# A change to a kernel

A Trainium2 kernel in raw Bass. Each change is traced through the code before it is run; then its result is given, and at the end why.

## The inputs

From the reference program:

~~~python
kernel_name = 'mk_conv_seq_d4_conv_nhwc256_r2_38a86e'
~~~

The reference program's inputs, by name, type and shape:

~~~text
x: float32 [64, 32, 32, 128]
L0_conv_w1: float32 [256, 256]
L0_conv_b1: float32 [256]
L0_conv_w2: float32 [256]
L0_conv_b2: float32 []
L0_conv_w_y: float32 [128]
L1_conv_Wq: float32 [128, 16]
L1_conv_bq: float32 [16]
L1_conv_Wk: float32 [128, 16]
L1_conv_bk: float32 [16]
L1_conv_Wv: float32 [128, 128]
L1_conv_bv: float32 [128]
L1_conv_gamma: float32 []
L2_conv_wq: float32 [128, 16]
L2_conv_bq: float32 [16]
L2_conv_wk: float32 [128, 16]
L2_conv_bk: float32 [16]
L2_conv_wv: float32 [128, 128]
L2_conv_bv: float32 [128]
L3_conv_w1: float32 [256, 256]
L3_conv_b1: float32 [256]
L3_conv_w2: float32 [256]
L3_conv_b2: float32 []
L3_conv_w_y: float32 [128]
~~~

## The kernel

This version passes the check below. Parts that the changes do not touch are left out, as marked.

~~~python
import math
from contextlib import ExitStack
import numpy as np
import concourse.bass as bass
from concourse import mybir
F32 = mybir.dt.float32
F32R = mybir.dt.float32r
ALU = mybir.AluOpType
ACT = mybir.ActivationFunctionType
AX_X = mybir.AxisListType.X
P = 128
SIDE = 32
CELLS = SIDE * SIDE
BATCH = 64
HID = 256
DQK = 16
BANK = 512
def spiral_path():
    cy = cx = SIDE // 2
    path, seen = [], set()
    def visit(ring, y, x):
        if 0 <= y < SIDE and 0 <= x < SIDE and (y, x) not in seen:
            seen.add((y, x))
            path.append((ring, y, x))
# ... lines 25 to 36 left out
LATE, OLD, NEW, STEP, EDGE = range(5)
def neighbours(y, x):
    near = ((y - 1, x), (y + 1, x), (y, x - 1), (y, x + 1))
    return [(a, b) for a, b in near if 0 <= a < SIDE and 0 <= b < SIDE]
def levels_of_cells():
    path = spiral_path()
    rank = {(y, x): n for n, (_, y, x) in enumerate(path)}
    level, ring = {}, {}
    for n, (r, y, x) in enumerate(path):
        earlier = [level[c] for c in neighbours(y, x) if rank[c] < n]
        level[y, x] = max(earlier, default=-1 if (y, x) != (0, 0) else 0) + 1
        ring[y, x] = r
    ending = {path[n][1:] for n in range(1, CELLS) if n + 1 == CELLS or path[n + 1][0] != path[n][0]}
    order = sorted(level, key=lambda c: (c in ending, level[c], ring[c]))
    return rank, level, ending, order
RANK, LEVEL, ENDING_CELLS, ORDER = levels_of_cells()
LEVELS = max(LEVEL.values()) + 1
STARTS = [sum(LEVEL[c] < lv and c not in ENDING_CELLS for c in ORDER) for lv in range(LEVELS + 1)]
OWN_LEVEL = [LEVEL[c] for c in ORDER]
CHUNK = 96
TAIL = 114
WINDOW = 452
def chunk_levels():
    first = [0, 2, 6, 8]
    for lv in range(8, TAIL):
        if STARTS[lv + 1] - STARTS[first[-1]] > CHUNK and lv > first[-1]:
            first.append(lv)
    return first + [TAIL]
CHUNKS = chunk_levels()
ENDING = len(CHUNKS) - 1
def chunk_cells(k):
    return slice(STARTS[TAIL], CELLS) if k == ENDING else slice(STARTS[CHUNKS[k]], STARTS[CHUNKS[k + 1]])
def chunk_size(k):
    return chunk_cells(k).stop - chunk_cells(k).start
# ... lines 71 to 79 left out
PLACES, ARENA = chunk_places()
PLACE = [k * CELLS + n for k in range(ENDING + 1) for n in range(chunk_size(k))]
def chunk_of_images(k, base, first, images):
    n = chunk_size(k)
    return slice(base + first * n, base + (first + images) * n)
def earlier_tenants(k):
    mine = range(PLACES[k], PLACES[k] + chunk_size(k))
    return [e for e in range(1, k) if k < ENDING and set(mine) & set(range(PLACES[e], PLACES[e] + chunk_size(e)))]
def wavefront():
    at = {c: PLACE[n] for n, c in enumerate(ORDER)}
# ... lines 90 to 135 left out
GRID, ENDS, SUMS_LATE, SUMS_OLD, SUMS_NEW, STEPS, EDGES, FIRST_READ, LAST_READ = wavefront()
def level_size(lv):
    return STARTS[lv + 1] - STARTS[lv] + (ENDS[lv] is not None)
def positive(engine, semaphore, value):
    if not isinstance(value, int) or value > 0:
        engine.wait_ge(semaphore, value)
IMAGES = 32
GROUPS = BATCH // IMAGES
HALVES = HID // P
WIDE = max(level_size(lv) for lv in range(LEVELS))
NC = ENDING + 1
LAYERS = 2
JOBS = LAYERS * BATCH
MT = CELLS // P
UNITS = 2 * MT
DEEP = 4
PROBS = 4
ROW_GROUP = P // 2
ROW_GROUPS = [slice(0, ROW_GROUP), slice(ROW_GROUP, P)]
COPIES = 3
LOW_COPY = {"q": 0, "k": 1}
TOP_ROW = 54
LN2 = math.log(2.0)
JOIN = 64
WEIGHED = 36
A, B, BOTH = range(3)
STREAMS = (A, B, BOTH)
SPAN = {A: range(JOIN), B: range(JOIN), BOTH: range(JOIN, LEVELS)}
PICTURES = {A: slice(0, IMAGES), B: slice(IMAGES, BATCH), BOTH: slice(0, BATCH)}
def count(c):
    return PICTURES[c].stop - PICTURES[c].start
def wait_loaded(engine, n, g, k, loaded, refilled, last_filled):
    if n == 0 or k not in FIRST_LOADS:
        engine.wait_ge(loaded[g][k], 16 * (n + 1))
    else:
        engine.wait_ge(refilled[g], 16 * len(FIRST_LOADS) * (IMAGES - (g == B)))
        if g == B:
            engine.wait_ge(last_filled, len(FIRST_LOADS))
def levels_done(n, c, lv):
    return n * len(SPAN[c]) + lv + 1 - SPAN[c].start
def late_count(n, c, lv):
    per = [len(SUMS_LATE[v]) for v in SPAN[c]]
    return n * sum(per) + sum(per[:lv - SPAN[c].start])
def step_turns(c, lv):
    return len(STEPS[lv]) * (2 if (c, lv) == (BOTH, JOIN) else 1)
def turn_count(n, c, lv):
    per = [len(SUMS_OLD[v]) + len(SUMS_NEW[v]) + len(EDGES[v]) + (step_turns(c, v) if v > WEIGHED else 0)
           for v in SPAN[c]]
    return n * sum(per) + sum(per[:lv - SPAN[c].start])
def streams_at(lv):
    return (A, B) if lv < JOIN else (BOTH,)
def own_parts(lv):
    n = STARTS[lv + 1] - STARTS[lv]
    return [(0, n, PLACE[STARTS[lv]])] * (n > 0) + ([(n, 1, ENDS[lv])] if ENDS[lv] is not None else [])
def columns(t, c, lv, o=0, k=None):
    n, b = level_size(lv), count(c)
    return t[:, 0:b * n].rearrange("p (b n) -> p b n", b=b)[:, :, o:o + (n if k is None else k)]
def cells(t, c, lv):
    return t[:, PICTURES[c], 0:level_size(lv)]
def first_chunks(lv, first_use):
    return [k for k in range(NC) if min(first_use[chunk_cells(k)]) == lv]
FIRST_LOADS = sorted((k for k in range(NC) if not earlier_tenants(k)),
                     key=lambda k: (min(FIRST_READ[chunk_cells(k)]), -chunk_size(k) if k else -CELLS))
KEPT = sum(chunk_size(k) for k in FIRST_LOADS if k != ENDING)
OPEN = STARTS[CHUNKS[ENDING - 1]]
def is_job(i):
    return 0 <= i < JOBS
def job_layer(i):
    return i // IMAGES % LAYERS
def job_image(i):
    return i // (LAYERS * IMAGES) * IMAGES + i % IMAGES
def half(h):
    return slice(h * BANK, (h + 1) * BANK)
def tile(m):
    return slice(m * P, (m + 1) * P)
def queries_at(g, h):
    return h if g == 0 else 1 - h
def network(nc, ctx, t):
    sb = lambda name, shape, dt=F32: ctx.enter_context(nc.sbuf_tensor(name, shape, dt))
    sem = lambda name: ctx.enter_context(nc.semaphore(name))
    psum = [ctx.enter_context(nc.psum_tensor(f"psum{n}", [P, CELLS], F32)) for n in range(4)]
    inner = [nc.dram_tensor(f"layer{n}_out", [BATCH, P, CELLS], F32, kind="Internal").ap() for n in range(3)]
    scan_weights = [[t[f"L{n}_conv_{w}"] for w in ("w1", "b1", "w2", "b2", "w_y")] for n in (0, 3)]
    heads = [[t[f"L1_conv_{w}"] for w in ("Wq", "bq", "Wk", "bk", "Wv", "bv")],
             [t[f"L2_conv_{w}"] for w in ("wq", "bq", "wk", "bk", "wv", "bv")]]
    shift_row = [nc.dram_tensor(f"shift_row{n}", [2, CELLS], F32, kind="Internal").ap() for n in range(2)]
    arena = sb("arena", [P, BATCH * ARENA])
    def chunk_block(k):
        return arena[:, chunk_of_images(k, BATCH * PLACES[k], 0, BATCH)].rearrange("p (b n) -> p b n", b=BATCH)
    def spot(c, place, w):
        k, n = divmod(place, CELLS)
        return chunk_block(k)[:, PICTURES[c], n:n + w]
    shared = [sb(f"shared{n}", [P, BATCH * WIDE]) for n in range(4)]
    near = [shared[n][:].rearrange("p (b n) -> p b n", b=BATCH) for n in range(2)]
    hidden = [shared[2 + h][:].rearrange("p (b n) -> p b n", b=BATCH) for h in range(HALVES)]
    w1_own = [sb(f"w1_own{n}", [P, HID]) for n in range(2)]
    w1_sum = [sb(f"w1_sum{n}", [P, HID]) for n in range(2)]
    b1_col = [sb(f"b1_col{n}", [P, HALVES]) for n in range(2)]
    w2_col = [sb(f"w2_col{n}", [P, HALVES]) for n in range(2)]
    w2wy = [[sb(f"w2wy{n}_{h}", [P, P]) for h in range(HALVES)] for n in range(2)]
    w2_ratio = [sb(f"w2_ratio{n}", [P, 1]) for n in range(2)]
    signs, choice = sb("signs", [P, HALVES]), sb("choice", [P, 4 + HALVES])
    wy_col = [sb(f"wy_col{n}", [P, 1]) for n in range(2)]
    b2wy = [sb(f"b2wy{n}", [P, 1]) for n in range(2)]
    x = [sb(f"x{n}", [P, CELLS]) for n in range(DEEP)]
    q = [sb(f"q{n}", [P, CELLS], F32R) for n in range(3)]
    k = [sb(f"k{n}", [P, BANK], F32R) for n in range(DEEP)]
    v = [shared[n][:, half(0)] for n in range(2)]
    v_high = [sb(f"v_high{n}", [P, BANK], F32R) for n in range(2)]
    v_low = [sb(f"v_low{n}", [P, BANK], F32R) for n in range(2)]
    probs_high = [sb(f"probs_high{n}", [P, BANK], F32R) for n in range(2)]
    probs_low = [sb(f"probs_low{n}", [P, BANK], F32R) for n in range(2)]
    probs = [shared[2 + n // 2][:, half(n % 2)] for n in range(PROBS)]
    top = [sb(f"top{n}", [P, MT]) for n in range(2)]
    total = [sb(f"total{n}", [P, MT]) for n in range(2)]
    guess = [sb(f"guess{n}", [P, MT]) for n in range(2)]
    shrink = [sb(f"shrink{n}", [P, MT]) for n in range(2)]
    ratio, excess, square, slope, log_sum = (sb(n, [P, MT]) for n in ("ratio", "excess", "square", "slope", "log_sum"))
    shift = [sb(f"shift{n}", [P, 2 * MT], F32R) for n in range(2)]
    turned = [sb(f"turned{n}", [2 * MT, P]) for n in range(2)]
    wq_rows = [sb(f"wq_rows{n}", [P, ROW_GROUP]) for n in range(LAYERS)]
# ... lines 257 to 268 left out
    mix_ps, misc_ps = psum[2][:, half(0)], psum[2][:, half(1)]
    def pre(c, lv, h):
        return psum[c if c != BOTH else 3 * (1 - lv % 2)][:, half(h)]
    def step(c, lv):
        return psum[2][:, half(c)] if c != BOTH else psum[1][:, half(lv % 2)]
# ... lines 274 to 282 left out
    weighed = [sem(f"weighed{c}") for c in (A, B)]
    heads_cleared, ident_filled, heads_in, heads_ready = (sem(n) for n in
                                                          ("heads_cleared", "ident_filled", "heads_in", "heads_ready"))
    x_in = [sem(f"x_in{n}") for n in range(DEEP)]
    out_stored = [sem(f"out_stored{n}") for n in range(DEEP)]
    k_raw, k_high, k_ready = sem("k_raw"), sem("k_high"), sem("k_ready")
    q_raw, q_high, q_ready = sem("q_raw"), sem("q_high"), sem("q_ready")
    v_raw, v_ready, v_rounded = sem("v_raw"), sem("v_ready"), sem("v_rounded")
    probs_rounded, probs_split = sem("probs_rounded"), sem("probs_split")
    rows_ready, row_max, row_summed = sem("rows_ready"), sem("row_max"), sem("row_summed")
    guess_ready, shrink_ready, log_turn, shift_ready = (sem(n) for n in
                                                        ("guess_ready", "shrink_ready", "log_turn", "shift_ready"))
    q_swapped, shift_stored, shift_placed = ([sem(f"{name}{n}") for n in range(2)]
                                             for name in ("q_swapped", "shift_stored", "shift_placed"))
    shift_rows, shift_turned = sem("shift_rows"), sem("shift_turned")
    keys_ready, probs_ready, mixed, out_ready = (sem(n) for n in ("keys_ready", "probs_ready", "mixed", "out_ready"))
    block = ctx.enter_context(nc.Block())
    HEADS_CLEARED = 4 * LAYERS + 2
    HEADS_IN = 16 * ((3 + 3 + 6 + 6 + 2) * LAYERS + 1)
    HEADS_READY = 18
    LOG_TURNS = 11
    @block.sync
    def _(sp):
        def wait_level(g, n, lv):
            c = g if lv < JOIN else BOTH
            sp.wait_ge(updated[c], levels_done(n, c, lv))
# ... lines 309 to 343 left out
        def load_first_images():
            for k in range(ENDING - 1):
                sp.wait_ge(stored[A][k], 16)
            sp.wait_ge(scan_weights_ready, 2 * (2 + HALVES))
            for i in range(DEEP):
                sp.dma_start(x[i][:, 0:OPEN], inner[0][i, :, 0:OPEN]).then_inc(x_in[i], 16)
# ... lines 350 to 371 left out
        def store_image(i):
            if is_job(i):
                sp.wait_ge(out_ready, 2 * i + 2)
                sp.dma_start(inner[job_layer(i) + 1][job_image(i), :, :], x[i % DEEP][:]
                             ).then_inc(out_stored[i % DEEP], 16)
        def swap_queries(i):
            if is_job(i):
                sp.wait_ge(q_ready, i + 1)
                for g in range(2):
                    sp.dma_start(q[i % 3][ROW_GROUPS[g], half(1)].bitcast(F32),
                                 q[i % 3][ROW_GROUPS[1 - g], half(0)].bitcast(F32)).then_inc(q_swapped[i % 2], 16)
        def store_shift(i):
            if is_job(i):
# ... lines 385 to 405 left out
        with nc.allow_non_contiguous_dma(reason="small weight columns"):
# ... lines 407 to 425 left out
            for b in range(DEEP):
                sp.wait_ge(out_stored[b], 16 * (JOBS // DEEP))
            follow(1)
            for g in range(GROUPS):
# ... lines 430 to 432 left out
    def _(pool):
        for n in range(LAYERS):
            nc.gpsimd.memset(wq_rows[n][:], 0.0).then_inc(heads_cleared, 1)
            nc.gpsimd.memset(wk_rows[n][:], 0.0).then_inc(heads_cleared, 1)
            nc.gpsimd.memset(bq_rows[n][:], 0.0).then_inc(heads_cleared, 1)
            nc.gpsimd.memset(bk_rows[n][:], 0.0).then_inc(heads_cleared, 1)
        nc.gpsimd.memset(ident[:], 0.0).then_inc(heads_cleared, 1)
        pool.wait_ge(heads_cleared, 4 * LAYERS + 1)
        nc.gpsimd.affine_select(out=ident[:], in_=ident[:], compare_op=ALU.not_equal, fill=1.0,
                                base=0, pattern=[[-1, P]], channel_multiplier=1).then_inc(heads_cleared, 1)
        def late_sums(n, c, lv):
            for g in (A, B) if c == BOTH else (c,):
                for k in first_chunks(lv, FIRST_READ):
                    wait_loaded(pool, n, g, k, loaded, refilled, last_filled)
            if lv >= 2:
                for e in STREAMS if c == BOTH else (c,):
                    if lv - 2 in SPAN[e]:
                        pool.wait_ge(pre_ready[e], levels_done(n, e, lv - 2) * HALVES)
            turn = late_count(n, c, lv)
            for o, w, s0, s1 in SUMS_LATE[lv]:
                out = near[lv % 2][:, PICTURES[c], o:o + w]
                if s0 is None:
                    pool.wait_ge(late_ready[c], turn)
                in0 = out if s0 is None else spot(c, s0, w)
                nc.gpsimd.tensor_tensor(out, in0, spot(c, s1, w), ALU.add
                                        ).then_inc(late_ready[c], 1)
                turn += 1
        def split_probs(i, u):
            if is_job(i):
                n = UNITS // 2 * i + u // 2
                pool.wait_ge(probs_rounded, n + 1)
                nc.gpsimd.tensor_tensor(probs_low[n % 2][:], probs[u % PROBS], probs_high[n % 2][:], ALU.subtract
                                        ).then_inc(probs_split, 1)
        def log_sums(i):
            if not is_job(i):
                return
            turn = LOG_TURNS * i
            pool.wait_ge(shrink_ready, i + 1)
            nc.gpsimd.tensor_tensor(ratio[:], shrink[i % 2][:], total[i % 2][:], ALU.mult).then_inc(log_turn, 1)
            pool.wait_ge(log_turn, turn + 1)
            nc.gpsimd.tensor_scalar(excess[:], ratio[:], -1.0, None, ALU.add).then_inc(log_turn, 1)
            nc.gpsimd.tensor_tensor(log_sum[:], top[i % 2][:], guess[i % 2][:], ALU.subtract).then_inc(log_turn, 1)
            pool.wait_ge(log_turn, turn + 3)
            nc.gpsimd.tensor_tensor(square[:], excess[:], excess[:], ALU.mult).then_inc(log_turn, 1)
            nc.gpsimd.tensor_scalar(slope[:], excess[:], -0.25, 1.0 / 3.0, ALU.mult, ALU.add).then_inc(log_turn, 1)
            pool.wait_ge(log_turn, turn + 5)
            nc.gpsimd.tensor_tensor(slope[:], slope[:], excess[:], ALU.mult).then_inc(log_turn, 1)
        def shift_values(i):
            if not is_job(i):
                return
            turn = LOG_TURNS * i + 6
            high, low = shift[i % 2][:, 0:MT], shift[i % 2][:, MT:2 * MT]
            pool.wait_ge(log_turn, turn)
            nc.gpsimd.tensor_scalar(slope[:], slope[:], -0.5, None, ALU.add).then_inc(log_turn, 1)
            nc.gpsimd.tensor_tensor(log_sum[:], log_sum[:], excess[:], ALU.subtract).then_inc(log_turn, 1)
            pool.wait_ge(log_turn, turn + 2)
            nc.gpsimd.tensor_tensor(slope[:], slope[:], square[:], ALU.mult).then_inc(log_turn, 1)
            pool.wait_ge(log_turn, turn + 3)
            nc.gpsimd.tensor_tensor(ratio[:], log_sum[:], slope[:], ALU.subtract).then_inc(log_turn, 1)
            pool.wait_ge(log_turn, turn + 4)
            positive(pool, shift_rows, i - 1)
            nc.gpsimd.tensor_copy(high, ratio[:]).then_inc(log_turn, 1)
            pool.wait_ge(log_turn, turn + 5)
            nc.gpsimd.tensor_tensor(low, ratio[:], high, ALU.subtract).then_inc(shift_ready, 1)
        def scan(n):
            for lv in range(LEVELS):
                for c in streams_at(lv):
                    late_sums(n, c, lv)
        scan(0)
        for j in range(-3, JOBS + 1):
            for s in range(MT):
                split_probs(j, 2 * s + 1)
                if s == 2:
                    log_sums(j + 1)
                if s == 3:
                    shift_values(j + 1)
        pool.wait_ge(mixed, UNITS * JOBS)
        scan(1)
    @block.vector
    def _(dve):
        def larger_first(n):
            turn = n * 36
            rows = x[DEEP - 1][:, n * HID:(n + 1) * HID]
            part = [x[DEEP - 2][:, tile(m)] for m in range(6)]
            negated = x[DEEP - 2][:, 0:HID]
            nc.vector.tensor_scalar(negated, rows, -1.0, None, ALU.mult).then_inc(weights_turn, 1)
# ... lines 519 to 523 left out
            dve.wait_ge(weights_turn, turn + 2)
            nc.vector.tensor_tensor(part[0], rows[:, tile(1)], rows[:, tile(0)], ALU.is_gt).then_inc(weights_turn, 1)
            nc.vector.tensor_tensor(choice[:, 0:1], signs[:, 1:2], signs[:, 0:1], ALU.is_gt).then_inc(weights_turn, 1)
            dve.wait_ge(weights_turn, turn + 4)
            nc.vector.tensor_scalar(part[1], part[0], -1.0, 1.0, ALU.mult, ALU.add).then_inc(weights_turn, 1)
            nc.vector.tensor_scalar(choice[:, 1:2], choice[:, 0:1], -1.0, 1.0, ALU.mult, ALU.add
                                    ).then_inc(weights_turn, 1)
            turn += 6
            for w in (w1_own[n], w1_sum[n]):
                dve.wait_ge(weights_turn, turn)
                first, second = w[:, tile(0)], w[:, tile(1)]
                nc.vector.tensor_tensor(part[2], first, part[1], ALU.mult).then_inc(weights_turn, 1)
                nc.vector.tensor_tensor(part[3], second, part[0], ALU.mult).then_inc(weights_turn, 1)
                nc.vector.tensor_tensor(part[4], first, part[0], ALU.mult).then_inc(weights_turn, 1)
                nc.vector.tensor_tensor(part[5], second, part[1], ALU.mult).then_inc(weights_turn, 1)
                dve.wait_ge(weights_turn, turn + 4)
                nc.vector.tensor_tensor(first, part[2], part[3], ALU.add).then_inc(weights_turn, 1)
                nc.vector.tensor_tensor(second, part[4], part[5], ALU.add).then_inc(weights_turn, 1)
                turn += 6
            dve.wait_ge(weights_turn, turn)
# ... lines 544 to 565 left out
        def prepare_scan(n):
            dve.wait_ge(scan_weights_in[n], 16 * 9)
            larger_first(n)
            nc.vector.tensor_tensor(b2wy[n][:], b2wy[n][:], wy_col[n][:], ALU.mult).then_inc(scan_weights_ready, 1)
            for h in range(HALVES):
                nc.vector.tensor_scalar(w2wy[n][h][:], w2wy[n][h][:], w2_col[n][:, h:h + 1], None,
                                        ALU.mult).then_inc(scan_weights_ready, 1)
            dve.wait_ge(scan_weights_ready, (n + 1) * (2 + HALVES))
        def prepare_heads():
            dve.wait_ge(heads_in, HEADS_IN)
            nc.vector.tensor_copy(ident_r[:], ident[:]).then_inc(heads_ready, 1)
            nc.vector.tensor_tensor(bv_col[0][:], bv_col[0][:], gamma_col[:], ALU.mult).then_inc(heads_ready, 1)
            nc.vector.tensor_scalar(wv_sb[0][:], wv_sb[0][:], gamma_col[:], None, ALU.mult).then_inc(heads_ready, 1)
            turn = 3
            for a, g in LOW_COPY.items():
                first = slice(DQK * g, DQK * (g + 1))
                second = slice(ROW_GROUP + DQK * g, ROW_GROUP + DQK * (g + 1))
                nc.vector.tensor_reduce(low_rows[a][:], ident[:, first], AX_X, ALU.add).then_inc(heads_ready, 1)
                nc.vector.tensor_reduce(other_rows[:], ident[:, second], AX_X, ALU.add).then_inc(heads_ready, 1)
                turn += 2
                dve.wait_ge(heads_ready, turn)
                nc.vector.tensor_tensor(low_rows[a][:], low_rows[a][:], other_rows[:], ALU.add
                                        ).then_inc(heads_ready, 1)
                turn += 1
                dve.wait_ge(heads_ready, turn)
            nc.vector.tensor_reduce(top_ones[:], ident[:, TOP_ROW:TOP_ROW + 2], AX_X, ALU.add
                                    ).then_inc(heads_ready, 1)
            nc.vector.tensor_reduce(other_rows[:], ident[:, ROW_GROUP + TOP_ROW:ROW_GROUP + TOP_ROW + 2], AX_X,
                                    ALU.add).then_inc(heads_ready, 1)
            turn += 2
            dve.wait_ge(heads_ready, turn)
            nc.vector.tensor_tensor(top_ones[:], top_ones[:], other_rows[:], ALU.add).then_inc(heads_ready, 1)
            turn += 1
            dve.wait_ge(heads_ready, turn)
            for n in range(LAYERS):
                nc.vector.tensor_tensor(low_bias["k"][n][:], low_rows["k"][:], bk_rows[n][:], ALU.mult
                                        ).then_inc(heads_ready, 1)
                nc.vector.tensor_tensor(low_bias["q"][n][:], low_rows["q"][:], bq_rows[n][:], ALU.mult
                                        ).then_inc(heads_ready, 1)
                turn += 2
                dve.wait_ge(heads_ready, turn)
                nc.vector.tensor_tensor(bk_rows[n][:], bk_rows[n][:], top_ones[:], ALU.add).then_inc(heads_ready, 1)
                turn += 1
            dve.wait_ge(heads_ready, HEADS_READY)
# ... lines 610 to 645 left out
        def sums(n, c, lv):
            old_sums(n, c, lv)
            new_sums(n, c, lv)
        def weigh(n, c, lv):
            dve.wait_ge(tanh_ready[c], levels_done(n, c, lv) * HALVES)
            nc.vector.scalar_tensor_tensor(cells(hidden[0], c, lv), cells(hidden[1], c, lv), w2_ratio[n][:],
                                           cells(hidden[0], c, lv), ALU.mult, ALU.add).then_inc(weighed[c], 1)
# ... lines 653 to 674 left out
        def scan(n):
            weigh(n, A, 0)
            for c in (A, B):
                old_sums(n, c, 1)
            for lv in range(WEIGHED):
                for c in (A, B):
                    update(n, c, lv)
                    new_sums(n, c, lv + 1)
                    if c == A:
                        weigh(n, B, lv)
                    elif lv + 1 < WEIGHED:
                        weigh(n, A, lv + 1)
                    if lv + 2 <= WEIGHED:
                        old_sums(n, c, lv + 2)
                    else:
                        sums(n, c, lv + 2)
                if (n, lv) == (0, 20):
                    prepare_scan(1)
            for lv in range(WEIGHED, JOIN - 1):
                for c in (A, B):
                    add_steps(n, c, lv + 1)
                    update(n, c, lv)
                    if lv + 2 < JOIN:
                        sums(n, c, lv + 2)
            sums(n, BOTH, JOIN)
            add_steps(n, BOTH, JOIN)
            for c in (A, B):
                update(n, c, JOIN - 1)
            for lv in range(JOIN, LEVELS):
                if lv + 1 < LEVELS:
                    sums(n, BOTH, lv + 1)
                    add_steps(n, BOTH, lv + 1)
                update(n, BOTH, lv)
        def row_maximum(i, m):
            if is_job(i):
                if m == 0:
                    positive(dve, shift_ready, i - 1)
                dve.wait_ge(rows_ready, MT * i + m + 1)
                nc.vector.reduce_max(top[i % 2][:, m:m + 1], rows_ps[m % 2][:], AX_X, negate=True
                                     ).then_inc(row_max, 1)
        def split_keys(i):
            if is_job(i):
                n = job_layer(i)
                dve.wait_ge(k_raw, i + 1)
                nc.vector.tensor_scalar(k[i % DEEP][:], misc_ps, low_rows["k"][:], low_bias["k"][n][:], ALU.mult, ALU.add
                                        ).then_inc(k_high, 1)
                dve.wait_ge(k_high, i + 1)
                nc.vector.scalar_tensor_tensor(k[i % DEEP][:], misc_ps, bk_rows[n][:], k[i % DEEP][:],
                                               ALU.add, ALU.subtract).then_inc(k_ready, 1)
        def split_queries(i):
            if is_job(i):
                n = job_layer(i)
                dve.wait_ge(q_raw, i + 1)
                nc.vector.tensor_scalar(q[i % 3][:, half(0)], misc_ps, low_rows["q"][:], low_bias["q"][n][:],
                                        ALU.mult, ALU.add).then_inc(q_high, 1)
                dve.wait_ge(q_high, i + 1)
                nc.vector.scalar_tensor_tensor(q[i % 3][:, half(0)], misc_ps, bq_rows[n][:], q[i % 3][:, half(0)],
                                               ALU.add, ALU.subtract).then_inc(q_ready, 1)
        def take_shift(i):
            if is_job(i):
                dve.wait_ge(shift_rows, i + 1)
                positive(dve, shift_stored[i % 2], 16 * (i // 2))
                nc.vector.tensor_copy(turned[i % 2][:], misc_ps[0:2 * MT, 0:P]).then_inc(shift_turned, 1)
        def round_probs(i, u):
            if is_job(i):
                n = UNITS // 2 * i + u // 2
                dve.wait_ge(probs_ready, UNITS * i + u + 1)
                positive(dve, mixed, 2 * (n - 2) + 2)
                nc.vector.tensor_copy(probs_high[n % 2][:], probs[u % PROBS]).then_inc(probs_rounded, 1)
        def low_values(i):
            if is_job(i):
                dve.wait_ge(v_rounded, i + 1)
                nc.vector.tensor_tensor(v_low[i % 2][:], misc_ps, v_high[i % 2][:], ALU.subtract
                                        ).then_inc(v_ready, 1)
        def guess_log(i):
            if is_job(i):
                dve.wait_ge(row_summed, MT * (i + 1))
                nc.vector.tensor_scalar(guess[i % 2][:], total[i % 2][:].bitcast(mybir.dt.int32), LN2 / 2.0**23,
                                        -(127.0 - 0.043) * LN2, ALU.mult, ALU.add).then_inc(guess_ready, 1)
        def output(i, h):
            if is_job(i):
                dve.wait_ge(mixed, UNITS * i + MT * (h + 1))
                nc.vector.scalar_tensor_tensor(x[i % DEEP][:, half(h)], mix_ps, bv_col[job_layer(i)][:],
                                               x[i % DEEP][:, half(h)], ALU.add, ALU.add).then_inc(out_ready, 1)
        def attention(j, s):
            if s == 1:
                output(j - 1, 1)
            if s == 5:
                output(j, 0)
            row_maximum(j + 1 + (s + 6) // MT, (s + 6) % MT)
            if s == 2:
                guess_log(j + 1)
            if s == 3:
                low_values(j + 1)
            if s == 5:
                take_shift(j + 1)
            if s == 6:
                split_keys(j + 3)
            if s == 7:
                split_queries(j + 3)
            round_probs(j, 2 * s + 1)
        prepare_scan(0)
        scan(0)
        prepare_heads()
        for j in range(-3, JOBS + 1):
            for s in range(MT):
                attention(j, s)
        dve.wait_ge(mixed, UNITS * JOBS)
        scan(1)
    @block.scalar
    def _(act):
        def squash(n, c, lv):
            for h in range(HALVES):
                act.wait_ge(pre_ready[c], (levels_done(n, c, lv) - 1) * HALVES + h + 1)
                nc.scalar.activation(cells(hidden[h], c, lv), columns(pre(c, lv, h), c, lv), ACT.Tanh,
                                     bias=b1_col[n][:, h:h + 1]).then_inc(tanh_ready[c], 1)
        def exponentials(i, u):
            if is_job(i):
                act.wait_ge(keys_ready, UNITS * i + u + 1)
                if u % 2 == 0:
                    positive(act, mixed, UNITS * i + u - PROBS + 1)
                else:
                    positive(act, probs_split, UNITS // 2 * i + u // 2 - PROBS // 2 + 1)
                nc.scalar.activation(probs[u % PROBS], keys_ps[u % 2], ACT.Exp).then_inc(probs_ready, 1)
        def row_sums(i, m):
            if is_job(i):
                act.wait_ge(row_max, MT * i + m + 1)
                nc.scalar.activation(rows_ps[m % 2][:], rows_ps[m % 2][:], ACT.Exp, bias=top[i % 2][:, m:m + 1],
                                     accum_out=total[i % 2][:, m:m + 1]).then_inc(row_summed, 1)
        def values(i, h):
            if is_job(i):
                act.wait_ge(v_raw, 2 * i + h + 1)
                if h == 0:
                    nc.scalar.activation(v[i % 2], misc_ps, ACT.Copy).then_inc(v_ready, 1)
                else:
                    nc.scalar.activation(v_high[i % 2][:], misc_ps, ACT.Copy).then_inc(v_rounded, 1)
        def shrink_sums(i):
            if is_job(i):
                act.wait_ge(guess_ready, i + 1)
                nc.scalar.activation(shrink[i % 2][:], guess[i % 2][:], ACT.Exp, scale=-1.0).then_inc(shrink_ready, 1)
        def attention(j, s):
            row_sums(j + 1 + (s + 5) // MT, (s + 5) % MT)
            exponentials(j, 2 * s)
            exponentials(j, 2 * s + 1)
            if s == 2:
                shrink_sums(j + 1)
            if s in (1, 3):
                values(j + 1, s // 2)
        def load_scan_weights(n):
            w1, b1, w2, b2, w_y = scan_weights[n]
            act.dma_start(w1_own[n][:], w1[0:P, :]).then_inc(scan_weights_in[n], 16)
            act.dma_start(w1_sum[n][:], w1[P:2 * P, :]).then_inc(scan_weights_in[n], 16)
            with nc.allow_non_contiguous_dma(reason="small weight columns"):
                act.dma_start(b1_col[n][:], b1.rearrange("(h p) -> p h", p=P)).then_inc(scan_weights_in[n], 16)
                act.dma_start(w2_col[n][:], w2.rearrange("(h p) -> p h", p=P)).then_inc(scan_weights_in[n], 16)
                for h in range(HALVES):
                    act.dma_start(w2wy[n][h][:], w_y.rearrange("(a c) -> a c", a=1).to_broadcast([P, P])
                                  ).then_inc(scan_weights_in[n], 16)
                act.dma_start(wy_col[n][:], w_y.rearrange("(c a) -> c a", a=1)).then_inc(scan_weights_in[n], 16)
                act.dma_start(b2wy[n][:], b2.to_broadcast([P, 1])).then_inc(scan_weights_in[n], 16)
        def load_weight_rows(n):
            act.dma_start(x[DEEP - 1][:, n * HID:(n + 1) * HID], scan_weights[n][2].rearrange("(a c) -> a c", a=1).to_broadcast([P, HID])
                          ).then_inc(scan_weights_in[n], 16)
        def fill_first_images():
            for i in range(DEEP):
                for k in (ENDING - 1, ENDING):
                    nc.scalar.activation(x[i][:, chunk_cells(k)], chunk_block(k)[:, i, :], ACT.Copy
                                         ).then_inc(x_tail, 1)
        def fill_last_picture():
            i = JOBS - 1
            act.wait_ge(out_ready, 2 * i + 1)
            for k in sorted(FIRST_LOADS):
                if k == ENDING:
                    act.wait_ge(out_ready, 2 * i + 2)
                nc.scalar.activation(chunk_block(k)[:, job_image(i), :], x[i % DEEP][:, chunk_cells(k)], ACT.Copy
                                     ).then_inc(last_filled, 1)
        with nc.allow_non_contiguous_dma(reason="rows to all partitions"):
# ... lines 852 to 854 left out
            load_weight_rows(1)
        act.wait_ge(weights_turn, 26)
        for lv in range(LEVELS):
            for c in streams_at(lv):
                squash(0, c, lv)
        act.wait_ge(updated[BOTH], len(SPAN[BOTH]))
        fill_first_images()
        act.wait_ge(heads_in, HEADS_IN)
        act.wait_ge(scan_weights_in[1], 16 * 9)
        for j in range(-3, JOBS + 1):
            for s in range(MT):
                attention(j, s)
        fill_last_picture()
        act.wait_ge(mixed, UNITS * JOBS)
        for lv in range(LEVELS):
            for c in streams_at(lv):
                squash(1, c, lv)
    @block.tensor
    def _(pe):
        def own_products(n, c, lv):
            for g in (A, B) if c == BOTH else (c,):
                for k in first_chunks(lv, OWN_LEVEL):
                    wait_loaded(pe, n, g, k, loaded, refilled, last_filled)
            for h in range(HALVES):
                for m, (o, w, place) in enumerate(own_parts(lv)):
                    nc.tensor.matmul(columns(pre(c, lv, h), c, lv, o, w), w1_own[n][:, tile(h)],
                                     spot(c, place, w), start=(m == 0), stop=False,
                                     skip_group_check=True)
        def near_products(n, c, lv):
# ... lines 884 to 891 left out
        def steps(n, c, lv):
# ... lines 893 to 899 left out
            for h in range(HALVES):
                pe.wait_ge(tanh_ready[c], (levels_done(n, c, lv) - 1) * HALVES + h + 1)
                mm = nc.tensor.matmul(columns(step(c, lv), c, lv), w2wy[n][h][:], cells(hidden[h], c, lv),
                                      start=(h == 0), stop=(h == HALVES - 1))
            mm.then_inc(step_ready[c], 1)
        def scan(n):
            own_products(n, A, 0)
            pe.wait_ge(scan_weights_ready, n * (2 + HALVES) + 1)
            near_products(n, A, 0)
            own_products(n, B, 0)
            pe.wait_ge(scan_weights_ready, (n + 1) * (2 + HALVES))
            for lv in range(WEIGHED):
                steps(n, A, lv)
                near_products(n, B, lv)
                own_products(n, A, lv + 1)
                steps(n, B, lv)
                near_products(n, A, lv + 1)
                own_products(n, B, lv + 1)
            near_products(n, B, WEIGHED)
            for lv in range(WEIGHED, JOIN):
                for c in (A, B):
                    steps(n, c, lv)
                    if lv + 1 < JOIN:
                        own_products(n, c, lv + 1)
                        near_products(n, c, lv + 1)
            own_products(n, BOTH, JOIN)
            for lv in range(JOIN, LEVELS):
                near_products(n, BOTH, lv)
                steps(n, BOTH, lv)
                if lv + 1 < LEVELS:
                    own_products(n, BOTH, lv + 1)
        def key_energies(i, u):
# ... lines 932 to 938 left out
            nc.tensor.matmul(keys_ps[g], k[i % DEEP][ROW_GROUPS[g], tile(m)],
                             q[i % 3][ROW_GROUPS[g], half(queries_at(g, h))], start=True, stop=True).then_inc(keys_ready, 1)
        def row_energies(i, m):
            if not is_job(i):
                return
            if m == 0:
                pe.wait_ge(k_ready, i + 1)
                pe.wait_ge(q_ready, i + 1)
                pe.wait_ge(q_swapped[i % 2], 32 * (i // 2 + 1))
            positive(pe, row_summed, MT * i + m - 1)
            h, r = m // (MT // 2), m % (MT // 2)
            for g in range(2):
                mm = nc.tensor.matmul(rows_ps[m % 2][:, half(g)],
                                      q[i % 3][ROW_GROUPS[g], tile(queries_at(g, h) * MT // 2 + r)],
                                      k[i % DEEP][ROW_GROUPS[g], :], start=True, stop=True)
            mm.then_inc(rows_ready, 1)
        def mix(i, u):
            if not is_job(i):
                return
            h, m = u // MT, u % MT
            if u == 0:
                pe.wait_ge(v_ready, 2 * i + 2)
            if m == 0:
                positive(pe, out_ready, 2 * i + h)
            t = tile(m // 2)
            if m % 2 == 0:
                pe.wait_ge(probs_ready, UNITS * i + u + 1)
                nc.tensor.matmul(mix_ps, v[i % 2][:, t], probs[u % PROBS], start=(m == 0), stop=False
                                 ).then_inc(mixed, 1)
            else:
                n = UNITS // 2 * i + u // 2
                pe.wait_ge(probs_rounded, n + 1)
                nc.tensor.matmul(mix_ps, v_high[i % 2][:, t], probs_high[n % 2][:], start=False, stop=False)
                nc.tensor.matmul(mix_ps, v_low[i % 2][:, t], probs_high[n % 2][:], start=False, stop=False)
                pe.wait_ge(probs_split, n + 1)
                nc.tensor.matmul(mix_ps, v_high[i % 2][:, t], probs_low[n % 2][:], start=False, stop=(m == MT - 1)
                                 ).then_inc(mixed, 1)
        def project_keys(i):
            if not is_job(i):
                return
            pe.wait_ge(x_in[i % DEEP], 16 * (i // DEEP + 1))
            if i < DEEP:
                pe.wait_ge(x_tail, 2 * (i + 1))
            positive(pe, q_ready, i)
            positive(pe, shift_turned, i - 1)
            for g in range(2):
                mm = nc.tensor.matmul(misc_ps[ROW_GROUPS[g], :], wk_rows[job_layer(i)][:], x[i % DEEP][:, half(g)],
                                      start=True, stop=True)
            mm.then_inc(k_raw, 1)
        def project_queries(i):
            if not is_job(i):
                return
            pe.wait_ge(k_ready, i + 1)
            for g in range(2):
                mm = nc.tensor.matmul(misc_ps[ROW_GROUPS[g], :], wq_rows[job_layer(i)][:], x[i % DEEP][:, half(g)],
                                      start=True, stop=True)
            mm.then_inc(q_raw, 1)
        def project_values(i, h):
            if not is_job(i):
                return
            if h == 0:
                pe.wait_ge(q_ready, min(i + 2, JOBS))
            else:
                pe.wait_ge(v_ready, 2 * i + 1)
            for m in range(MT // 2):
                mm = nc.tensor.matmul(misc_ps[:, tile(m)], x[i % DEEP][:, tile(h * MT // 2 + m)],
                                      wv_sb[job_layer(i)][:], start=True, stop=True)
            mm.then_inc(v_raw, 1)
        def turn_shift(i):
            if not is_job(i):
                return
            pe.wait_ge(shift_ready, i + 1)
            pe.wait_ge(v_ready, 2 * i + 2)
            nc.tensor.matmul(misc_ps[0:2 * MT, 0:P], shift[i % 2][:], ident_r[:], start=True, stop=True
                             ).then_inc(shift_rows, 1)
        def attention(j, s):
            key_energies(j, 2 * s)
            key_energies(j, 2 * s + 1)
            row_energies(j + 1 + (s + 6) // MT, (s + 6) % MT)
            if s in (1, 3):
                project_values(j + 1, s // 2)
            if s == 5:
                turn_shift(j + 1)
            if s == 6:
                project_keys(j + 3)
            if s == 7:
                project_queries(j + 3)
            for u in (2 * s - 2, 2 * s - 1):
                mix(j + u // UNITS, u % UNITS)
        pe.wait_ge(weights_turn, 14)
        scan(0)
        pe.wait_ge(heads_ready, HEADS_READY)
        pe.wait_ge(updated[BOTH], len(SPAN[BOTH]))
        for j in range(-3, JOBS + 1):
            for s in range(MT):
                attention(j, s)
        pe.wait_ge(scan_weights_ready, 2 * (2 + HALVES))
        pe.wait_ge(out_ready, 2 * JOBS)
        scan(1)
def build(nc, t):
    with ExitStack() as ctx:
        network(nc, ctx, t)
def kernel(**inputs):
# ... lines 1042 to 1050 left out
    t = {n: nc.dram_tensor(n, a.shape, F32, kind="ExternalInput").ap() for n, a in arrays.items()}
    t["y_cells"] = nc.dram_tensor("y_cells", [P, BATCH * CELLS], F32, kind="ExternalOutput").ap()
# ... lines 1053 to 1056 left out
        part = got[:, chunk_of_images(k, BATCH * chunk_cells(k).start, 0, BATCH)]
# ... lines 1058 to 1060 left out
~~~

## The check

Each version is built for the chip and then run in the instruction-level simulator with its race detector on. The run must end, and the outputs must be finite and agree with the reference within bounds. A version can fail by a data race, a semaphore race, a deadlock, NaN or inf, wrong values, a read of memory that it has not written, or a refusal by the build. The simulator fills memory that was never written with NaN and refuses most reads of bytes that still belong to an earlier tile.

## Change 1, to the kernel above

~~~diff
--- before.py
+++ after.py
@@ -53,9 +53,9 @@
 LEVELS = max(LEVEL.values()) + 1
 STARTS = [sum(LEVEL[c] < lv and c not in ENDING_CELLS for c in ORDER) for lv in range(LEVELS + 1)]
 OWN_LEVEL = [LEVEL[c] for c in ORDER]
-CHUNK = 96
+CHUNK = 80
 TAIL = 114
-WINDOW = 452
+WINDOW = 400
 def chunk_levels():
     first = [0, 2, 6, 8]
     for lv in range(8, TAIL):
@@ -148,6 +148,7 @@
 JOBS = LAYERS * BATCH
 MT = CELLS // P
 UNITS = 2 * MT
+SPLITS = UNITS * 3 // 4
 DEEP = 4
 PROBS = 4
 ROW_GROUP = P // 2
@@ -208,6 +209,16 @@
     return slice(h * BANK, (h + 1) * BANK)
 def tile(m):
     return slice(m * P, (m + 1) * P)
+def in_passes(u):
+    return u % 4 != 3
+def split_count(i, u):
+    return SPLITS * i + 3 * (u // 4) + u % 4
+WHOLE_TILES = [5, 7]
+SPLIT_TILES = [0, 4, 1, 2, 6, 3]
+SPLIT_PART = [slice(0, 2 * P), slice(2 * P, 6 * P)]
+RAW_PART = [slice(2 * P, 4 * P), slice(0, 4 * P)]
+def value_tiles(h):
+    return WHOLE_TILES + SPLIT_TILES[:2] if h == 0 else SPLIT_TILES[2:]
 def queries_at(g, h):
     return h if g == 0 else 1 - h
 def network(nc, ctx, t):
@@ -240,11 +251,11 @@
     x = [sb(f"x{n}", [P, CELLS]) for n in range(DEEP)]
     q = [sb(f"q{n}", [P, CELLS], F32R) for n in range(3)]
     k = [sb(f"k{n}", [P, BANK], F32R) for n in range(DEEP)]
-    v = [shared[n][:, half(0)] for n in range(2)]
-    v_high = [sb(f"v_high{n}", [P, BANK], F32R) for n in range(2)]
-    v_low = [sb(f"v_low{n}", [P, BANK], F32R) for n in range(2)]
-    probs_high = [sb(f"probs_high{n}", [P, BANK], F32R) for n in range(2)]
-    probs_low = [sb(f"probs_low{n}", [P, BANK], F32R) for n in range(2)]
+    v = [shared[n][:, 0:P * len(WHOLE_TILES)] for n in range(2)]
+    v_high = [sb(f"v_high{n}", [P, P * len(SPLIT_TILES)], F32R) for n in range(2)]
+    v_low = [sb(f"v_low{n}", [P, P * len(SPLIT_TILES)], F32R) for n in range(2)]
+    probs_high = [sb(f"probs_high{n}", [P, BANK], F32R) for n in range(PROBS)]
+    probs_low = [sb(f"probs_low{n}", [P, BANK], F32R) for n in range(PROBS)]
     probs = [shared[2 + n // 2][:, half(n % 2)] for n in range(PROBS)]
     top = [sb(f"top{n}", [P, MT]) for n in range(2)]
     total = [sb(f"total{n}", [P, MT]) for n in range(2)]
@@ -296,6 +307,7 @@
                                              for name in ("q_swapped", "shift_stored", "shift_placed"))
     shift_rows, shift_turned = sem("shift_rows"), sem("shift_turned")
     keys_ready, probs_ready, mixed, out_ready = (sem(n) for n in ("keys_ready", "probs_ready", "mixed", "out_ready"))
+    whole_mixed = sem("whole_mixed")
     block = ctx.enter_context(nc.Block())
     HEADS_CLEARED = 4 * LAYERS + 2
     HEADS_IN = 16 * ((3 + 3 + 6 + 6 + 2) * LAYERS + 1)
@@ -459,9 +471,9 @@
                 turn += 1
         def split_probs(i, u):
             if is_job(i):
-                n = UNITS // 2 * i + u // 2
+                n = split_count(i, u)
                 pool.wait_ge(probs_rounded, n + 1)
-                nc.gpsimd.tensor_tensor(probs_low[n % 2][:], probs[u % PROBS], probs_high[n % 2][:], ALU.subtract
+                nc.gpsimd.tensor_tensor(probs_low[n % PROBS][:], probs[u % PROBS], probs_high[n % PROBS][:], ALU.subtract
                                         ).then_inc(probs_split, 1)
         def log_sums(i):
             if not is_job(i):
@@ -501,12 +513,14 @@
         scan(0)
         for j in range(-3, JOBS + 1):
             for s in range(MT):
-                split_probs(j, 2 * s + 1)
+                for u in (2 * s, 2 * s + 1):
+                    if in_passes(u):
+                        split_probs(j, u)
                 if s == 2:
                     log_sums(j + 1)
                 if s == 3:
                     shift_values(j + 1)
-        pool.wait_ge(mixed, UNITS * JOBS)
+        pool.wait_ge(mixed, SPLITS * JOBS)
         scan(1)
     @block.vector
     def _(dve):
@@ -737,14 +751,15 @@
                 nc.vector.tensor_copy(turned[i % 2][:], misc_ps[0:2 * MT, 0:P]).then_inc(shift_turned, 1)
         def round_probs(i, u):
             if is_job(i):
-                n = UNITS // 2 * i + u // 2
+                n = split_count(i, u)
                 dve.wait_ge(probs_ready, UNITS * i + u + 1)
-                positive(dve, mixed, 2 * (n - 2) + 2)
-                nc.vector.tensor_copy(probs_high[n % 2][:], probs[u % PROBS]).then_inc(probs_rounded, 1)
-        def low_values(i):
-            if is_job(i):
-                dve.wait_ge(v_rounded, i + 1)
-                nc.vector.tensor_tensor(v_low[i % 2][:], misc_ps, v_high[i % 2][:], ALU.subtract
+                positive(dve, mixed, n - PROBS + 1)
+                nc.vector.tensor_copy(probs_high[n % PROBS][:], probs[u % PROBS]).then_inc(probs_rounded, 1)
+        def low_values(i, h):
+            if is_job(i):
+                dve.wait_ge(v_rounded, 2 * i + h + 1)
+                part, raw = SPLIT_PART[h], RAW_PART[h]
+                nc.vector.tensor_tensor(v_low[i % 2][:, part], misc_ps[:, raw], v_high[i % 2][:, part], ALU.subtract
                                         ).then_inc(v_ready, 1)
         def guess_log(i):
             if is_job(i):
@@ -753,7 +768,7 @@
                                         -(127.0 - 0.043) * LN2, ALU.mult, ALU.add).then_inc(guess_ready, 1)
         def output(i, h):
             if is_job(i):
-                dve.wait_ge(mixed, UNITS * i + MT * (h + 1))
+                dve.wait_ge(mixed, SPLITS * i + SPLITS // 2 * (h + 1))
                 nc.vector.scalar_tensor_tensor(x[i % DEEP][:, half(h)], mix_ps, bv_col[job_layer(i)][:],
                                                x[i % DEEP][:, half(h)], ALU.add, ALU.add).then_inc(out_ready, 1)
         def attention(j, s):
@@ -761,25 +776,27 @@
                 output(j - 1, 1)
             if s == 5:
                 output(j, 0)
+            if s in (2, 4):
+                low_values(j + 1, s // 4)
             row_maximum(j + 1 + (s + 6) // MT, (s + 6) % MT)
             if s == 2:
                 guess_log(j + 1)
-            if s == 3:
-                low_values(j + 1)
             if s == 5:
                 take_shift(j + 1)
             if s == 6:
                 split_keys(j + 3)
             if s == 7:
                 split_queries(j + 3)
-            round_probs(j, 2 * s + 1)
+            for u in (2 * s, 2 * s + 1):
+                if in_passes(u):
+                    round_probs(j, u)
         prepare_scan(0)
         scan(0)
         prepare_heads()
         for j in range(-3, JOBS + 1):
             for s in range(MT):
                 attention(j, s)
-        dve.wait_ge(mixed, UNITS * JOBS)
+        dve.wait_ge(mixed, SPLITS * JOBS)
         scan(1)
     @block.scalar
     def _(act):
@@ -791,10 +808,10 @@
         def exponentials(i, u):
             if is_job(i):
                 act.wait_ge(keys_ready, UNITS * i + u + 1)
-                if u % 2 == 0:
-                    positive(act, mixed, UNITS * i + u - PROBS + 1)
+                if in_passes(u):
+                    positive(act, probs_split, split_count(i, u) - 2)
                 else:
-                    positive(act, probs_split, UNITS // 2 * i + u // 2 - PROBS // 2 + 1)
+                    positive(act, whole_mixed, UNITS // 4 * i + u // 4)
                 nc.scalar.activation(probs[u % PROBS], keys_ps[u % 2], ACT.Exp).then_inc(probs_ready, 1)
         def row_sums(i, m):
             if is_job(i):
@@ -804,10 +821,10 @@
         def values(i, h):
             if is_job(i):
                 act.wait_ge(v_raw, 2 * i + h + 1)
+                nc.scalar.activation(v_high[i % 2][:, SPLIT_PART[h]], misc_ps[:, RAW_PART[h]], ACT.Copy
+                                     ).then_inc(v_rounded, 1)
                 if h == 0:
-                    nc.scalar.activation(v[i % 2], misc_ps, ACT.Copy).then_inc(v_ready, 1)
-                else:
-                    nc.scalar.activation(v_high[i % 2][:], misc_ps, ACT.Copy).then_inc(v_rounded, 1)
+                    nc.scalar.activation(v[i % 2], misc_ps[:, 0:P * len(WHOLE_TILES)], ACT.Copy).then_inc(v_ready, 1)
         def shrink_sums(i):
             if is_job(i):
                 act.wait_ge(guess_ready, i + 1)
@@ -865,7 +882,7 @@
             for s in range(MT):
                 attention(j, s)
         fill_last_picture()
-        act.wait_ge(mixed, UNITS * JOBS)
+        act.wait_ge(mixed, SPLITS * JOBS)
         for lv in range(LEVELS):
             for c in streams_at(lv):
                 squash(1, c, lv)
@@ -952,27 +969,31 @@
                                       q[i % 3][ROW_GROUPS[g], tile(queries_at(g, h) * MT // 2 + r)],
                                       k[i % DEEP][ROW_GROUPS[g], :], start=True, stop=True)
             mm.then_inc(rows_ready, 1)
-        def mix(i, u):
-            if not is_job(i):
-                return
-            h, m = u // MT, u % MT
-            if u == 0:
-                pe.wait_ge(v_ready, 2 * i + 2)
-            if m == 0:
-                positive(pe, out_ready, 2 * i + h)
-            t = tile(m // 2)
-            if m % 2 == 0:
+        def split_rows(u):
+            return tile(3 * (u % MT // 4) + u % 4)
+        def mix_high(i, u):
+            if is_job(i):
+                n = split_count(i, u)
+                if u == 0:
+                    pe.wait_ge(v_ready, 3 * i + 3)
+                if u % MT == 0:
+                    positive(pe, out_ready, 2 * i + u // MT)
+                pe.wait_ge(probs_rounded, n + 1)
+                nc.tensor.matmul(mix_ps, v_high[i % 2][:, split_rows(u)], probs_high[n % PROBS][:],
+                                 start=(u % MT == 0), stop=False)
+                nc.tensor.matmul(mix_ps, v_low[i % 2][:, split_rows(u)], probs_high[n % PROBS][:],
+                                 start=False, stop=False)
+        def mix_low(i, u):
+            if is_job(i):
+                n = split_count(i, u)
+                pe.wait_ge(probs_split, n + 1)
+                nc.tensor.matmul(mix_ps, v_high[i % 2][:, split_rows(u)], probs_low[n % PROBS][:],
+                                 start=False, stop=(u % MT == MT - 2)).then_inc(mixed, 1)
+        def mix_whole(i, u):
+            if is_job(i):
                 pe.wait_ge(probs_ready, UNITS * i + u + 1)
-                nc.tensor.matmul(mix_ps, v[i % 2][:, t], probs[u % PROBS], start=(m == 0), stop=False
-                                 ).then_inc(mixed, 1)
-            else:
-                n = UNITS // 2 * i + u // 2
-                pe.wait_ge(probs_rounded, n + 1)
-                nc.tensor.matmul(mix_ps, v_high[i % 2][:, t], probs_high[n % 2][:], start=False, stop=False)
-                nc.tensor.matmul(mix_ps, v_low[i % 2][:, t], probs_high[n % 2][:], start=False, stop=False)
-                pe.wait_ge(probs_split, n + 1)
-                nc.tensor.matmul(mix_ps, v_high[i % 2][:, t], probs_low[n % 2][:], start=False, stop=(m == MT - 1)
-                                 ).then_inc(mixed, 1)
+                nc.tensor.matmul(mix_ps, v[i % 2][:, tile(u % MT // 4)], probs[u % PROBS], start=False, stop=False
+                                 ).then_inc(whole_mixed, 1)
         def project_keys(i):
             if not is_job(i):
                 return
@@ -999,16 +1020,16 @@
             if h == 0:
                 pe.wait_ge(q_ready, min(i + 2, JOBS))
             else:
-                pe.wait_ge(v_ready, 2 * i + 1)
-            for m in range(MT // 2):
-                mm = nc.tensor.matmul(misc_ps[:, tile(m)], x[i % DEEP][:, tile(h * MT // 2 + m)],
+                pe.wait_ge(v_ready, 3 * i + 2)
+            for m, at in enumerate(value_tiles(h)):
+                mm = nc.tensor.matmul(misc_ps[:, tile(m)], x[i % DEEP][:, tile(at)],
                                       wv_sb[job_layer(i)][:], start=True, stop=True)
             mm.then_inc(v_raw, 1)
         def turn_shift(i):
             if not is_job(i):
                 return
             pe.wait_ge(shift_ready, i + 1)
-            pe.wait_ge(v_ready, 2 * i + 2)
+            pe.wait_ge(v_ready, 3 * i + 3)
             nc.tensor.matmul(misc_ps[0:2 * MT, 0:P], shift[i % 2][:], ident_r[:], start=True, stop=True
                              ).then_inc(shift_rows, 1)
         def attention(j, s):
@@ -1023,8 +1044,16 @@
                 project_keys(j + 3)
             if s == 7:
                 project_queries(j + 3)
-            for u in (2 * s - 2, 2 * s - 1):
-                mix(j + u // UNITS, u % UNITS)
+            i, u = j + (2 * s - 2) // UNITS, (2 * s - 2) % UNITS
+            if s % 2 == 1:
+                mix_high(i, u)
+                mix_high(i, u + 1)
+                mix_low(i, u)
+            else:
+                mix_whole(i, u + 1)
+                mix_low(i, u - 1)
+                mix_high(i, u)
+                mix_low(i, u)
         pe.wait_ge(weights_turn, 14)
         scan(0)
         pe.wait_ge(heads_ready, HEADS_READY)
~~~

### Trace

1. Hunks in order.
- CHUNK 96→80, WINDOW 452→400: chunks, `ARENA`.
- `SPLITS` = 12.
- New `in_passes`, `split_count`, `value_tiles`, tile lists.
- `v` 256 columns; `v_high`/`v_low` 768; `probs_high`/`probs_low` four slots.
- New semaphore `whole_mixed`.
- Pool: `split_probs` on units with u%4≠3; final `mixed` wait.
- DVE: `round_probs`, `low_values(i,h)` at s=2,4, `output`, final wait.
- ACT: `exponentials` waits, `values` (two reads of `misc_ps`), final wait.
- PE: `mix` split in three, `project_values`, `turn_shift`, order in `attention`.

2. Space. `v_high`/`v_low` grow 4×1 KiB, the `probs_*` tiles 4×2 KiB: 12 KiB per partition. A drop of 52 cells × 64 images × 4 B would free 13 KiB. `chunk_places` is left out, so the total cannot be formed.

3. Counts per job. `probs_rounded`, `probs_split`, `mixed`: 12. `whole_mixed`: 4. `v_rounded`: 2. `v_ready`: 3 (ACT copy of `v`, `low_values` h=0, h=1). `split_count` gives u=0,1,2→0,1,2; u=4,5,6→3,4,5; u=14→11.

4. PE order at (j,s), with u=(2s−2)%16.
- s=1: high0, high1, low0.
- s=2: whole3, low1, high2, low2.
- s=3: high4, high5, low4.
- s=4: whole7, low5, high6, low6 (`stop`, u%8==6).
- s=5 to 7 and s=0 of j+1 repeat this for units 8 to 15.
`mixed` rises in n order. `start` is on high0 and high8, the first of each group. `output` waits 12i+6 and 12i+12, that is low6 and low14, the last matmuls of each half. `out_ready ≥ 2i+u//MT` still guards the restart of `mix_ps`.

5. Can `probs[u%4]` be overwritten early? The readers of unit u−4 are the DVE round and then the Pool split, whose n is `split_count`−3. The wait `probs_split ≥ split_count−2` is that split's count, and the split waited on `probs_rounded`. For u=4, job 0: n=3, wait 1, split of unit 0. For u=0, job 1: n=12, wait 10, n=9 is unit 12. Whole units: u=7 waits `whole_mixed ≥ 4i+1`, whole3; u=3 waits 4i, unit 15 of the previous job. Each matches its slot.

6. `probs_high[n%4]` reuse: `mixed ≥ n−3` means low(n−4) is complete. The Trainium skill, TensorE page, states that matmuls end in program order, so high(n−4) is complete too. low(n−4) waited on the split of n−4. `probs_low[n%4]` is written after `probs_rounded ≥ n+1`, which follows the same `mixed` wait. Both rings are guarded.

7. Deadlock in the mix chain? DVE round of unit 2s+1 at (j,s) needs low(n−4): for u=5, n=4, low0, issued at PE s=1. PE at s=2 needs probs of unit 3 (ACT s=1), split1, round2 and split2, all from steps ≤1. DVE `output(j,0)` at s=5 needs low6 from PE s=4, which needs split6 from Pool s=3. That split precedes `shift_values` and follows `log_sums` at s=2, which needs ACT s=2 and DVE `guess_log` at s=2. Before it DVE runs `low_values(j+1,0)`, needing ACT s=1. No cycle.

8. Does `v_ready` count unambiguously? Increment 3i+1 must be the ACT copy or `low_values(i,0)`; they come from two engines in either order. PE waits 3i+2, which needs both, since the third depends on `project_values(i,1)`, behind that wait. 3i+3 needs all three. Increments of job i+1 come after `project_values(i+1,0)`, later than `turn_shift(i)` in PE order. `mix_high(i,0)` at (i,1) waits 3i+3 after `project_values(i+1,0)` is issued, but the earlier `turn_shift(i)` wait already saw that value. `project_values(i,1)` at s=3 needs DVE s=2, and `turn_shift` at s=5 needs DVE s=4; neither closes a loop.

9. Tile mapping. `split_rows` gives m=0,1,2,4,5,6 → positions 0..5 → x tiles 0,4,1,2,6,3. m=3,7 → `v` tiles 0,1 → x tiles 5,7. So m=0..7 uses x tiles 0,4,1,5,2,6,3,7. The old code used tile m//2 for even m and 4+m//2 for odd m: the same sequence. For h=0 `misc_ps` holds 5,7,0,4, and `RAW_PART[0]` (columns 256..511) goes to `SPLIT_PART[0]`; for h=1 it holds 1,2,6,3 and goes to columns 256..767. Values line up.

10. Accesses to `misc_ps` at h=0. `misc_ps` is `psum[2][:, half(1)]`, 512 fp32, one bank, all 128 partitions. ACT at s=1 issues first `activation(v_high[...], misc_ps[:, RAW_PART[h]]).then_inc(v_rounded, 1)`, then `activation(v[i % 2], misc_ps[:, 0:P * len(WHOLE_TILES)]).then_inc(v_ready, 1)`. DVE `low_values(i,0)` waits only `v_rounded ≥ 2i+1` and reads `misc_ps[:, 256:512]`. Is that read ordered with ACT's second read of columns 0..255?

11. DVE waits before `low_values(j+1,0)` at s=2. At s=1: `output(j−1,1)` waits on `mixed` from PE (j,0); `row_maximum(j+1,7)` waits on `rows_ready`, from `row_energies` at PE s=1, which waits `row_summed` for tile 5 (ACT s=0); the rounds of units 2 wait `probs_ready` for unit 2, issued on ACT at s=1 before `values`. Unit 3 has no round. So the latest ACT event DVE has seen is `v_rounded`, raised by the instruction just before the `v` copy. In the other direction, ACT waits on nothing between its two copies. For job 0 (j=−1) the rounds are skipped and DVE reaches the wait at once, so it starts when the first copy ends, as ACT begins the second.

12. Is this a fault when both only read, on disjoint columns? The Trainium skill, PSUM page, states that a ScalarE read and a VectorE read on one bank and quadrant collide whether or not the columns overlap, with an error and wrong data for the readers. In the old code DVE read `misc_ps` only after the sole ACT read of that half, through `v_rounded`. The new h=0 path has ACT and DVE reading the same bank with no semaphore between them, in every job, first in job 0. This is a PSUM bank conflict.

13. h=1: ACT makes one read, and `low_values(i,1)` waits `v_rounded ≥ 2i+2`, so those two are ordered. `turn_shift` overwrites only after 3i+3.

14. Writes of `v`, `v_high`, `v_low` slot i%2 follow `project_values(i,0)` at PE (i−1,1), which comes after the last mix of job i−2 at (i−1,0); matmul order carries that through `v_raw`.

15. Final waits `mixed ≥ 12·128` are met by low14 of job 127, issued after whole15, so `shared` is free for `scan(1)`. `key_energies` is partly left out; `probs_ready` and `keys_ready` counts are unchanged.

16. Weighing. Counts, rings and tile mapping close. The space total and the new chunk placement rest on lines left out and could refuse the build earlier, but nothing printed indicates it. The printed lines leave the ACT copy into `v` and the DVE `low_values(i,0)` read unordered on the `misc_ps` bank, first at job 0 after `scan(0)`. The forecast is a data race of the bank-conflict kind; a pass remains possible only if read-against-read on one bank goes unflagged.

Verdict before the run: it fails with a data race (chance of passing: 25 in 100).

### Result

The version failed with a data race.

~~~text
PsumBankConflict: PSUM bank conflict (core 0): DVE READ(psum2) and the earlier Activation READ(psum2) both use PSUM bank 5, partitions 0-31, and nothing orders them: the earlier instruction is Activation instruction #407 and engine DVE is only synchronized with Activation instructions through #406.
Prior Instruction I-27765 : ACT Activation out=[dt.float32@shared0_set:[[1024, 128], [1, 256]]] in=[dt.float32@psum2_set+512:[[1024, 128], [1, 256]], 0, 1, 0] func=ActivationFunctionType.Copy  update:S[v_ready]++1
Current Instruction I-14277 : DVE TensorTensor wait:S[v_rounded]>=1 out=[dt.float32r@v_low0_set:[[768, 128], [1, 256]]] in=[dt.float32@psum2_set+768:[[1024, 128], [1, 256]], dt.float32r@v_high0_set:[[768, 128], [1, 256]]] op=AluOpType.subtract  update:S[v_ready]++1
~~~

## Trying a fix

Steps 10 to 12 found this fault. Activation #407 is the copy into `v` (`shared0`), #406 the `v_high` copy behind `S[v_rounded]>=1`, and the DVE subtract is `low_values(0, 0)`. Raising `v_rounded` from the later of the two copies orders both.

~~~diff
--- before.py
+++ after.py
@@ -822,8 +822,8 @@
             if is_job(i):
                 act.wait_ge(v_raw, 2 * i + h + 1)
+                if h == 0:
+                    nc.scalar.activation(v[i % 2], misc_ps[:, 0:P * len(WHOLE_TILES)], ACT.Copy).then_inc(v_ready, 1)
                 nc.scalar.activation(v_high[i % 2][:, SPLIT_PART[h]], misc_ps[:, RAW_PART[h]], ACT.Copy
                                      ).then_inc(v_rounded, 1)
-                if h == 0:
-                    nc.scalar.activation(v[i % 2], misc_ps[:, 0:P * len(WHOLE_TILES)], ACT.Copy).then_inc(v_ready, 1)
         def shrink_sums(i):
             if is_job(i):
~~~

The `v` copy now precedes the `v_high` copy on the same engine, so `v_rounded >= 2i+1` covers both reads before DVE touches the bank. `v_ready` still gains three per job, and its first two increments become ordered. No wait or byte is added, so no new deadlock or space risk arises. The remaining risk is a later fault that this early stop hid, in the new probability rings or chunk placement; the printed counts close. Chance of passing: 88 in 100.

The patched version passed the check.

The run confirms in the simulator that both ScalarE reads are ordered before the subtract, and that the counts, rings and space pass too; the patched version was not run on a chip. The patch cures the fault and keeps the whole change. It gives up only the overlap of the `v` copy with `low_values(i, 0)`, which the bank forbids anyway. A wait for `v_ready >= 3 * i + 1` before the h=0 subtract would be another place, not run.

## Why change 1 failed

The Trainium skill, "PSUM — Partial Sum Buffer", gives the deciding rule: two engines may not access one bank and quadrant at once, even when both only read and the columns are disjoint. Before the change, each half had a single ACT read, and `v_rounded` hung on the one that `low_values` followed.

On a chip. Reads that overlap raise an error (status 1004) and mostly return wrong data, by the same page (not run).

The trace in hindsight. One detail of step 11 is too strong: for job 0 DVE does not reach the wait "at once", since `row_maximum(0, 7)` at s=1 is not skipped and stands before it; the missing order is the same. Steps 10 to 12 decided the forecast and, apart from that detail, hold. Step 2's 13 KiB is what the change frees only if the left-out `chunk_places` makes the arena smaller by the 52 cells that `WINDOW` loses. The results settle both doubts of step 16: the build accepted the space, and a read against a read on one bank is flagged. The patched version differs only in `values`, so in the simulator the counts, rings and tile mapping of steps 3 to 9 held.

To carry over. When a change gives one engine another access to a PSUM bank and quadrant that a second engine also uses, check that something orders each pair of their accesses, in either direction. A semaphore raised by the first of two ScalarE reads does not cover the second. Disjoint columns and read-only access do not make the pair safe.
